# A change to a kernel

A Trainium2 kernel in raw Bass. Each change is traced through the code before it is run; then its result is given, and at the end why.

## The inputs

From the reference program:

~~~python
kernel_name = 'mk_adaln_ffn_d1_seqx_r8_d5fad7'
~~~

The reference program's inputs, by name, type and shape:

~~~text
x: float32 [16, 128, 128]
cond_64: float32 [16, 64]
mask_BxS_bf1: bool [16, 128]
L0_cond_g_norm: float32 [128]
L0_cond_Wq: float32 [128, 1024]
L0_cond_Wkv: float32 [128, 128]
L0_cond_q_scale: float32 [64]
L0_cond_k_scale: float32 [64]
L0_cond_null_attn_bias: float32 [16]
L0_cond_w0: float32 [1, 128]
L0_cond_b0: float32 [128]
L0_cond_g0: float32 [128]
L0_cond_w1: float32 [128, 128]
L0_cond_b1: float32 [128]
L0_cond_g1: float32 [128]
L0_cond_w2: float32 [128, 16]
L0_cond_b2: float32 [16]
L0_cond_Wout: float32 [1024, 128]
L0_cond_g_out: float32 [128]
L0_ffn_sg: float32 [352, 128]
L0_ffn_su: float32 [352, 128]
L0_ffn_sd: float32 [128, 352]
L0_ffn_rg: float32 [7, 352, 128]
L0_ffn_ru: float32 [7, 352, 128]
L0_ffn_rd: float32 [7, 128, 352]
L0_ffn_wr: float32 [7, 128]
L0_ffn_rb: float32 [7]
~~~

## The kernel

This version passes the check below. Parts that the changes do not touch are left out, as marked.

~~~python
from contextlib import ExitStack
import concourse.bass as bass
from concourse import mybir
ALU = mybir.AluOpType
ACT = mybir.ActivationFunctionType
AX_X = mybir.AxisListType.X
F32 = mybir.dt.float32
F32R = mybir.dt.float32r
I32 = mybir.dt.int32
U32 = mybir.dt.uint32
P = 128
# ... lines 12 to 18 stand in the diff
def adaln_ffn_kernel(nc: bass.Bass, x, cond, mask, g_norm, wq, wkv, q_scale, k_scale, null_bias, w0, b0, g0,
                     w1, b1, g1, w2, b2, wout, g_out, shared_gate, shared_up, shared_down, routed_gate, routed_up, routed_down, router_w, router_bias, out):
    NB, S, D = x.shape
    H = null_bias.shape[0]
    DH = cond.shape[1]
    HD = H * DH
    NE, I, _ = routed_gate.shape
# ... lines 26 to 44 stand in the diff
    E = NE + 1
    EARLY, LATE = range(4), range(4, NE + 1)
    TOP = 2
    ROUTED = (TOP * NB * S + NE * (P - 1)) // P
# ... lines 49 to 54 left out
    with ctx:
        def sb(name, shape, dt=F32):
            return ctx.enter_context(nc.sbuf_tensor(name, shape, dt))
        def sem(name):
            return ctx.enter_context(nc.semaphore(name))
        def shared(tile, at, *shape, parts=P):
            n = 1
            for k in shape:
                n *= k
            dims = " ".join(f"d{k}" for k in range(len(shape)))
            return tile[0:parts, at:at + n].rearrange(f"p ({dims}) -> p {dims}", **{f"d{k}": v for k, v in enumerate(shape)})
        bank = [ctx.enter_context(nc.psum_tensor(f"bank{i}", [P, 512], F32)) for i in range(8)]
# ... lines 67 to 72 left out
        xnT = sb("xnT", [P, NB * S])
        wq_sb = sb("wq_sb", [P, HD])
        wkv_sb = sb("wkv_sb", [P, 2 * DH])
        wo_sb = sb("wo_sb", [P, QT, D])
        gcol = sb("gcol", [P, 1])
        kq = sb("kq", [P, 3])
# ... lines 79 to 86 stand in the diff
        biasm = shared(biasm_space, 0, 2, H, KEYS)
        kdup = shared(biasm_space, 0, NB + 1, 2, DH)
        madd = sb("madd", [P, NB, KEYS])
        b2r = sb("b2r", [P, H])
# ... lines 91 to 99 left out
        qT = shared(q_space, 0, 2, QT * P)
# ... lines 101 to 104 left out
        sq = sb("sq", [P, QT * P])
# ... lines 106 to 108 left out
        rn = sb("rn", [P, 2, H])
        norm_in = sb("norm_in", [P, 2, 32])
        p_space = sb("p_space", [P, 2 * H * KEYS])
# ... lines 112 to 125 stand in the diff
        graw = tuple(shared(tile, at, 2, ICH, D, parts=IC) for tile, at in ((oT_space, 0), (oT_space, GRAW), (o_space, 2 * DRAW)))
        draw = tuple(shared(tile, at, DRAW) for tile, at in ((o_space, 0), (o_space, DRAW), (oT_space, 2 * GRAW)))
# ... lines 128 to 134 stand in the diff
        YT = xnT
        yh = sb("yh", [P, 2, P], F32R)
        yl = sb("yl", [P, 2, P], F32R)
        act_sb = shared(sq, 0, 2, I)
# ... lines 139 to 165 left out
        before = shared(q_space, 2 * P, P)
# ... lines 167 to 176 left out
        gor = sb("gor", [P, D])
        dma_x = [sem(f"dma_x{g}") for g in range(NB // 4)]
        dma_wq, dma_scales, dma_mask, dma_mlp0, dma_mlp, dma_rows, dma_null, dma_wo = (sem(n) for n in (
            "dma_wq", "dma_scales", "dma_mask", "dma_mlp0", "dma_mlp", "dma_rows", "dma_null", "dma_wo"))
# ... lines 181 to 197 stand in the diff
        sums_kept, sums_turned = sem("sums_kept"), sem("sums_turned")
        (rows_filled, rows_sent, sort_consts, load_made, ranks_made, table_made, row_index_made, send0_made, send1_made,
         tile_turned, dest_kept) = (sem(n) for n in (
             "rows_filled rows_sent sort_consts load_made ranks_made table_made row_index_made send0_made send1_made "
             "tile_turned dest_kept").split())
        rows_loaded = [sem(f"rows_loaded{m}") for m in range(RING)]
        result_sent = [sem(f"result_sent{m}") for m in range(RING)]
        result_loaded = [sem(f"result_loaded{g}") for g in range(NB // 4)]
        (mlp_normed, mlp_active, mlp_turned, mlp_kept, mlp_made, hrev_made, w_scaled, x_centred, x_squared, x_normed,
         x_turned, xT_kept, kv_made, k_kept, v_kept, kq_made, nullb_made, k_squared, k_normed, k_turned, kT_kept, kT_odd_kept, y_centred, y_squared, y_normed,
         y_turned, yT_kept, router_turned, router_kept, logits_made, gap_made, gap_exped) = (sem(n) for n in (
# ... lines 209 to 212 left out
        def spread(ap, n):
            return ap.unsqueeze(2).to_broadcast([ap.shape[0], ap.shape[1], n])
# ... lines 215 to 229 stand in the diff
                     "shared" if u - k < NB else "routed")
            for u in range(RING):
                single(u)
            with eng.Fori(0, NB // RING - 1) as i:
# ... lines 234 to 307 left out
        def _(pool):
            done = 0
            def own(ins):
                nonlocal done
                done += 1
                ins.then_inc(pool_step, 1)
                pool.wait_ge(pool_step, done)
            own(nc.gpsimd.memset(ident[:, :], 0.0))
            nc.gpsimd.affine_select(out=ident[:, :], in_=ident[:, :], compare_op=ALU.not_equal, fill=1.0, base=0,
                                    pattern=[[-1, P]], channel_multiplier=1).then_inc(const_made, 1)
            own(nc.gpsimd.memset(hsel[:, :, :], 1.0))
            own(nc.gpsimd.affine_select(out=hsel[:, :, :], in_=hsel[:, :, :], compare_op=ALU.is_ge, fill=0.0, base=0,
                                        pattern=[[2 * DH, QT // GROUPS], [-DH, P // GROUPS]], channel_multiplier=1))
            nc.gpsimd.affine_select(out=hsel[:, :, :], in_=hsel[:, :, :], compare_op=ALU.is_ge, fill=0.0, base=DH - 1,
                                    pattern=[[-2 * DH, QT // GROUPS], [DH, P // GROUPS]], channel_multiplier=-1).then_inc(const_made, 1)
            nc.gpsimd.iota(pos[:, :], pattern=[[0, 1]], base=P - 1, channel_multiplier=-1,
# ... lines 324 to 339 stand in the diff
            nc.gpsimd.iota(dest[:, :, :], pattern=[[NB * S, TOP], [S, NB]], base=0, channel_multiplier=1).then_inc(const_made, 1)
            nc.gpsimd.memset(row_index[:, :, :], 0).then_inc(const_made, 1)
            nc.gpsimd.memset(dest_ring[:, :], 0).then_inc(const_made, 1)
            nc.gpsimd.memset(tile_expert[:, :], 1).then_inc(const_made, 1)
            pool.wait_ge(dma_wq, 48)
            nc.gpsimd.tensor_scalar(wkv_sb[:, :], wkv_sb[:, :], gcol[:, 0:1], None, ALU.mult).then_inc(w_scaled, 1)
            nc.gpsimd.tensor_scalar(wq_sb[:, :], wq_sb[:, :], gcol[:, 0:1], None, ALU.mult).then_inc(w_scaled, 1)
            pool.wait_ge(w_scaled, 2)
            pool.wait_ge(dma_mask, 16)
            nc.gpsimd.tensor_scalar(madd[:, :, 0:S], mask_u8[:, :, :], 1.0, -NEG, ALU.subtract, ALU.mult).then_inc(mask_made, 1)
            def split_expert(e):
                for k in range(2):
                    pool.wait_ge(expert_kept, 2 * e + k + 1)
                    nc.gpsimd.tensor_copy(GH[:, e, k, :], whole[e % 2][:, k, :]).then_inc(expert_split, 1)
                    pool.wait_ge(expert_split, 4 * e + 2 * k + 1)
                    nc.gpsimd.tensor_tensor(GL[:, e, k, :], whole[e % 2][:, k, :], GH[:, e, k, :].bitcast(F32), ALU.subtract).then_inc(expert_split, 1)
# ... lines 356 to 391 stand in the diff
            nc.gpsimd.memset(run_up[:, :, :, :], 0.0).then_inc(sort_consts, 1)
            nc.gpsimd.memset(tiles_up[:, :, :], 0.0).then_inc(sort_consts, 1)
            pool.wait_ge(sort_consts, 3)
            nc.gpsimd.affine_select(out=before[:, :], in_=ones[:, :], compare_op=ALU.is_gt, fill=0.0, base=0,
                                    pattern=[[1, P]], channel_multiplier=-1).then_inc(sort_consts, 1)
            pool.wait_ge(sort_consts, 4)
            pool.wait_ge(y_normed, 2)
            nc.gpsimd.tensor_copy(send[0][:, :, 0:D], y_sb[:, :, :]).then_inc(send0_made, 1)
            pool.wait_ge(rows_filled, 16)
            pool.wait_ge(row_index_made, 1)
# ... lines 402 to 407 stand in the diff
            def send_result(r, m):
                pool.wait_ge(down_kept, r + (NB + 1))
                nc.gpsimd.indirect_dma_start(
                    out=result_dram[:, :], out_offset=bass.IndirectOffsetOnAxis(ap=dest_ring[:, m:m + 1], axis=0),
# ... lines 412 to 417 left out
        def keep_expert(act, e):
            for k in range(2):
                act.wait_ge(expert_turned, 3 * e + k + 1)
# ... lines 421 to 430 left out
        def _(act):
# ... lines 432 to 438 left out
            act.dma_start(mask_u8[:, :, :], bass.AP(mask.tensor, 0, [[0, P], [S, NB], [1, S]])).then_inc(dma_mask, 16)
            act.wait_ge(mlp_normed, 1)
            nc.scalar.activation(hA[:, :], hA[:, :], ACT.Silu).then_inc(mlp_active, 1)
            for g in range(NB // 4):
# ... lines 443 to 450 stand in the diff
            act.dma_start(router_sb[:, :], router_w).then_inc(dma_rows, 16)
            act.dma_start(wo_sb[:, :, :], wout.rearrange("(t p) n -> p t n", p=P)).then_inc(dma_wo, 16)
            keep_expert(act, 0)
            for g in range(NB // 4):
                act.wait_ge(x_turned, g + 1)
                nc.scalar.activation(xnT[:, g * 512:(g + 1) * 512], bank[g % 4][:, :], ACT.Copy).then_inc(xT_kept, 1)
# ... lines 457 to 463 stand in the diff
            act.wait_ge(dma_scales, 16 * SCALE_DMAS)
# ... lines 465 to 470 stand in the diff
                for k in range(2):
                    rows = slice(k * DH, (k + 1) * DH)
                    last = nc.scalar.activation(KB[rows, 4 * g:4 * g + 4, k, 0:S],
# ... lines 474 to 476 left out
            def square_y(k):
                b = slice(0, Y_FIRST) if k == 0 else slice(Y_FIRST, NB)
                act.wait_ge(y_centred, k + 1)
                nc.scalar.activation(y_squares[:, b, :], y_sb[:, b, :], ACT.Square).then_inc(y_squared, 1)
            def step(t, p, on):
                q = 1 - p
                def keep_q(c):
                    if on(0):
# ... lines 485 to 510 stand in the diff
                        act.wait_ge(p_turned, n + 1)
                        need(act, mixed, n - 1)
                        nc.scalar.activation(pT[:, c % 2, :], bank[turned_bank(t, c)][:, :], ACT.Copy).then_inc(p_kept, 1)
                def keep_sums():
# ... lines 515 to 543 stand in the diff
                if g == Y_FIRST // 4:
                    square_y(1)
                act.wait_ge(y_turned, g + 1)
                nc.scalar.activation(YT[:, g * 512:(g + 1) * 512], bank[g % 4][:, :], ACT.Copy).then_inc(yT_kept, 1)
            act.wait_ge(y_normed, 2)
            nc.scalar.activation(send[1][:, :, 0:D], y_sb[:, :, :], ACT.Copy).then_inc(send1_made, 1)
            act.wait_ge(gap_made, 1)
            nc.scalar.activation(share[:, 1, :], share[:, 3, :], ACT.Exp).then_inc(gap_exped, 1)
            def step(u, m, lap, kind):
                if kind(3):
                    n = u - 3
                    act.wait_ge(h_turned, n + 1)
                    need(act, down_made, n - 1)
                    nc.scalar.activation(hT[:, (m - 3) % 2, :], bank[4 + (m - 3) % 2][0:IC, 0:ICH * P],
                                         ACT.Copy).then_inc(hT_kept, 1)
                if kind(0):
                    need(act, up_made, u - 1)
                    if kind(0) == "shared":
                        src = YT[:, bass.ds(u * P, P)]
                    else:
                        act.wait_ge(tile_turned, u - (NB - 1))
                        src = bank[6][:, 0:P]
                    nc.scalar.activation(yh[:, m % 2, :], src, ACT.Copy).then_inc(yh_made, 1)
                if kind(1):
                    n = u - 1
                    act.wait_ge(gate_made, n + 1)
                    need(act, h_made, n - 1)
                    nc.scalar.activation(act_sb[:, (m - 1) % 2, :], bank[2 * ((m - 1) % 2)][:, 0:I], ACT.Silu).then_inc(silu_made, 1)
# ... lines 572 to 574 left out
        def _(dve):
            done = 0
            def own(ins):
                nonlocal done
                done += 1
# ... lines 580 to 587 stand in the diff
                    last = nc.vector.scalar_tensor_tensor(y, tmp, 1.5, y, ALU.add, ALU.mult)
# ... lines 589 to 591 left out
            def layer_norm_small(g):
# ... lines 593 to 597 left out
                nc.vector.tensor_tensor(hA[:, :], hA[:, :], mlp_r[:, g, :], ALU.mult).then_inc(mlp_normed, 1)
# ... lines 599 to 625 left out
            for g in range(NB // 4):
                dve.wait_ge(kv_made, g + 1)
                kv = bank[g % 4][:, :].rearrange("p (b n) -> p b n", b=4)
# ... lines 629 to 648 left out
            for g in range(0, NB // 4, 2):
                dve.wait_ge(k_turned, g + 1)
                for k in range(2):
                    rows = slice(k * DH, (k + 1) * DH)
# ... lines 653 to 657 left out
            for k in range(2):
                rows = slice(k * DH, (k + 1) * DH)
# ... lines 660 to 685 left out
            def gain_y(k):
                b = y_part(k)
                nc.vector.tensor_tensor(y_sb[:, b, :], y_sb[:, b, :], gor[:, :].unsqueeze(1).to_broadcast([P, b.stop - b.start, D]),
                                        ALU.mult).then_inc(y_normed, 1)
            def step(t, p, on):
                q = 1 - p
                def scores(c):
                    if on(1):
                        n = NCH * (t - 1) + c
                        dve.wait_ge(scored, n + 1)
                        dve.wait_ge(biasm_made, n + 1)
# ... lines 697 to 704 stand in the diff
                            last = nc.vector.scalar_tensor_tensor(Pb[:, q, h, :], src, rn[:, q, h:h + 1],
# ... lines 706 to 744 stand in the diff
                        def link(ins):
# ... lines 746 to 750 left out
                        sums = bank[7][:, P:2 * P].rearrange("p (j m) -> p j m", j=GROUPS)[:, :, 0:H // GROUPS]
                        link(nc.vector.tensor_scalar(norm_in[:, 0, 0:H].rearrange("p (i j r) -> p i j r", j=GROUPS, r=2),
# ... lines 753 to 776 stand in the diff
            nc.vector.tensor_copy(router_wT[:, 0:NE], bank[4][:, 0:NE]).then_inc(router_kept, 1)
# ... lines 778 to 780 left out
            for k in range(TOP):
                nc.vector.tensor_copy(send[k][:, :, DEST_AT].bitcast(I32), dest[:, k, :]).then_inc((send0_made, send1_made)[k], 1)
# ... lines 783 to 837 left out
            def step(u, m, lap, kind):
                if kind(0):
                    if kind(0) == "routed":
                        r = u - NB
                        dve.wait_ge(rows_loaded[m], 16 * (lap - NB // RING + 1))
                        src = bank[6][:, 0:P]
                    else:
                        src = YT[:, bass.ds(u * P, P)]
                    dve.wait_ge(yh_made, u + 1)
                    nc.vector.tensor_tensor(yl[:, m % 2, :], src, yh[:, m % 2, :].bitcast(F32), ALU.subtract).then_inc(yl_made, 1)
                    if kind(0) == "routed":
                        nc.vector.tensor_copy(share_of[:, bass.ds(r, 1)], rows_in[:, m, SHARE_AT:DEST_AT])
                        nc.vector.tensor_copy(dest_of[:, bass.ds(r, 1)], rows_in[:, m, DEST_AT:ROW].bitcast(U32)).then_inc(dest_kept, 1)
                if kind(1):
                    n, q = u - 1, (m - 1) % 2
                    dve.wait_ge(silu_made, n + 1)
                    dve.wait_ge(up_made, n + 1)
                    need(dve, h_turned, n - 1)
                    up = bank[2 * q + 1][:, 0:I]
                    if kind(1) == "shared":
                        ins = nc.vector.tensor_tensor(h_sb[:, q, 0:I], act_sb[:, q, :], up, ALU.mult)
                    else:
                        dve.wait_ge(dest_kept, n - NB + 1)
                        ins = nc.vector.scalar_tensor_tensor(h_sb[:, q, 0:I], act_sb[:, q, :], share_of[:, bass.ds(n - NB, 1)],
                                                             up, ALU.mult, ALU.mult)
                    ins.then_inc(h_made, 1)
                if kind(3):
                    n, q = u - 3, (m - 3) % RING
                    dve.wait_ge(down_made, n + 1)
                    if kind(3) == "shared":
                        xb = xs[:, bass.ds(n, 1), :].rearrange("p a d -> p (a d)")
                        nc.vector.tensor_tensor(xb, bank[7][:, 0:D], xb, ALU.add).then_inc(down_kept, 1)
                    else:
                        lap_n = lap - (1 if m < 3 else 0)
                        need(dve, result_sent[q], 16 * (lap_n - NB // RING))
                        nc.vector.tensor_copy(result[:, q, :], bank[7][:, 0:D])
                        nc.vector.tensor_copy(dest_ring[:, q:q + 1], dest_of[:, bass.ds(n - NB, 1)]).then_inc(down_kept, 1)
# ... lines 875 to 882 left out
        def _(pe):
            def turn(out, in_):
                n = in_.shape[0]
                return nc.tensor.transpose(out, in_, ident[0:n, 0:n])
            def mm(out, a, b, start, stop):
                return nc.tensor.matmul(out, a, b, start=start, stop=stop, skip_group_check=True)
# ... lines 889 to 932 left out
            pe.wait_ge(mlp_kept, 3)
# ... lines 934 to 939 stand in the diff
                    pe.wait_ge(k_normed, b // 4 + 1)
                if b == NB:
                    pe.wait_ge(kT_kept, 1)
                last = turn(bank[b // 4 % 4][:, (b % 4) * P:(b % 4 + 1) * P], kdup[:, b, :, :].rearrange("p a d -> p (a d)"))
                if b % 4 == 3 or b == NB:
# ... lines 945 to 993 stand in the diff
                        if at == 5:
                            need(pe, p_kept, n)
                        for k in range(HC):
                            last = turn(bank[at][:, k * P:(k + 1) * P], Pb[:, p, c * HC + k, 0:S])
                        last.then_inc(p_turned, 1)
                def mix(c):
# ... lines 1000 to 1029 stand in the diff
                                      sq[:, k * P:(k + 1) * P], i == 0, k >= QT - GROUPS)
                        last.then_inc(sumsq_made, 1)
                def turn_sums():
# ... lines 1033 to 1066 stand in the diff
                mix(0)
                turn_p(1)
# ... lines 1069 to 1071 left out
                turn_p(2)
                sum_squares()
# ... lines 1074 to 1083 stand in the diff
                pe.wait_ge(y_normed, 1 if batches.start == 0 else 2)
                for b in batches:
                    last = turn(bank[b // 4][:, (b % 4) * P:(b % 4 + 1) * P], y_sb[:, b, :])
# ... lines 1087 to 1101 left out
            def step(u, m, lap, kind):
# ... lines 1103 to 1111 left out
                if kind(1):
# ... lines 1113 to 1116 left out
                    for k, made in ((0, gate_made), (1, up_made)):
                        o = bank[2 * q + k][:, 0:I]
                        high, low = (w[:, bass.ds(e, 1), k, :].rearrange("p a i -> p (a i)") for w in (GH, GL))
# ... lines 1120 to 1157 left out
    for i, (shape, dtype) in enumerate(_OUTS):
# ... lines 1159 to 1164 left out
~~~

## The check

Each version is built for the chip and then run in the instruction-level simulator with its race detector on. The run must end, and the outputs must be finite and agree with the reference within bounds. A version can fail by a data race, a semaphore race, a deadlock, NaN or inf, wrong values, a read of memory that it has not written, or a refusal by the build. The simulator fills memory that was never written with NaN and refuses most reads of bytes that still belong to an earlier tile. The race detector takes semaphore waits and drains, with what follows from them, as order. Queue order serves between TensorE's matmuls and transposes, except in the row-tile case below; on another engine it does not order a compute instruction's write after an earlier compute instruction's read, whatever the distance. It also counts as data races, when nothing orders them, two engines on one PSUM bank and 32-partition quadrant, reads included; two matmuls from different row tiles of one tiling mode into one bank and quadrant; and two Pool instructions in which different Q7 cores both read or both write the same 16 partitions, the cores being counted from each operand's start partition. A wait on an engine's compute instruction covers its earlier compute instructions. Most reads of SBUF or PSUM bytes last written under another tensor's name are refused, padding included.

## Change 1, to the kernel above

~~~diff
--- before.py
+++ after.py
@@ -12,7 +12,7 @@
 NEG = -1e30
 EPS = 1e-5
 NORM_GUARD_SQ = 1e-24
-RSQRT_MAGIC = float(0x5F3759DF)
+RSQRT_MAGIC = 0x5F3759DF
 def need(eng, sem, value):
     if not isinstance(value, int) or value > 0:
         eng.wait_ge(sem, value)
@@ -26,19 +26,16 @@
     assert S == P and D == P and 2 * DH == P
     SCALE = 8.0
     KEYS = S + 1
-    VW = DH + 1
     HC = 4
     NCH = H // HC
     QT = HD // P
     HALF = QT // 2
     GROUPS = 4
-    STAGES = 4
-    PEEL = 4
-    Y_FIRST = NB - STAGES
+    STAGES = 3
+    Y_FIRST = NB - 4
     CHAIN = 11
-    CONSTS = 21
+    CONSTS = 20
     MLP0_DMAS, MLP_DMAS, ROW_DMAS, SCALE_DMAS, EXPERT_DMAS = 3, 5, 4, 5, 5
-    NULL_ROWS = 5 * H
     ICH = 3
     IC = P
     PAIR = 2 * P
@@ -79,8 +76,10 @@
         stat = sb("stat", [P, 8, 32])
         kraw = sb("kraw", [P, NB + 1, DH])
         KB = sb("KB", [P, NB, 2, KEYS])
-        V1 = sb("V1", [P, NB, VW])
-        NV = sb("NV", [NULL_ROWS, H, VW], F32R)
+        V = sb("V", [P, NB, DH])
+        vcol = sb("vcol", [P, 1])
+        vsel = sb("vsel", [P, QT, H])
+        null_out = sb("null_out", [H, D])
         bias = sb("bias", [P, H, KEYS])
         biasm_space = sb("biasm_space", [P, 2 * H * KEYS])
         BIASM_FREE = 2 * ICH * IC + 2 * ICH * P
@@ -112,14 +111,13 @@
         Pb = shared(p_space, 0, 2, H, KEYS)
         squares = shared(p_space, 0, NB, D)
         ksq = shared(p_space, H * KEYS, NB + 1, DH)
-        null_v = shared(biasm_space, (NB + 1) * 2 * DH, H, VW, parts=NULL_ROWS)
-        mx = sb("mx", [P, 2, H])
+        low = sb("low", [P, 2, H])
+        den = sb("den", [P, 2, H])
+        inv = sb("inv", [P, 2, H])
+        ints = sb("ints", [P, 2, H], I32)
         pT = sb("pT", [P, 2, HC * P])
-        pnT = sb("pnT", [NULL_ROWS, P], F32R)
-        pn3 = sb("pn3", [P, NULL_ROWS // H, H], F32R)
-        inv_den = sb("inv_den", [P, HC])
+        pnT = sb("pnT", [H, P])
         o_space = sb("o_space", [P, 2 * HD])
-        o_sb = shared(o_space, 0, 2, HD)
         oT_space = sb("oT_space", [P, 2 * QT * P])
         oT = shared(oT_space, 0, 2, QT * P)
         GRAW, DRAW = 2 * ICH * D, ICH * IC
@@ -128,7 +126,7 @@
         y_sb = xn
         y_squares = xnT[:, :].rearrange("p (b d) -> p b d", b=NB)
         send = (shared(p_space, 0, NB, ROW), shared(biasm_space, BIASM_FREE, NB, ROW))
-        whole = (shared(p_space, H * KEYS + (NB + 1) * DH, 2, I), shared(biasm_space, (NB + 1) * 2 * DH + H * VW, 2, I))
+        whole = (shared(p_space, H * KEYS + (NB + 1) * DH, 2, I), shared(biasm_space, (NB + 1) * 2 * DH, 2, I))
         GH = sb("GH", [P, E, 2, I], F32R)
         GL = sb("GL", [P, E, 2, I], F32R)
         DT = sb("DT", [IC, E, ICH, D])
@@ -181,17 +179,15 @@
         dma_expert = [sem(f"dma_expert{i}") for i in range(len(graw))]
         bias_stored, bias_loaded, out_stored = sem("bias_stored"), sem("bias_loaded"), sem("out_stored")
         const_made, pool_step, dve_step = (sem(n) for n in ("const_made", "pool_step", "dve_step"))
-        mask_made, null_made, null_split, pn_high, pn_split = (sem(n) for n in (
-            "mask_made", "null_made", "null_split", "pn_high", "pn_split"))
+        mask_made, null_made, null_turned, null_kept = (sem(n) for n in ("mask_made", "null_made", "null_turned", "null_kept"))
         expert_turned, expert_kept, expert_split, expert_low, expert_down = (sem(n) for n in (
             "expert_turned", "expert_kept", "expert_split", "expert_low", "expert_down"))
         q_made, q_kept, q_squared, sumsq_made, rnorm_step, rnorm_made = (sem(n) for n in (
             "q_made", "q_kept", "q_squared", "sumsq_made", "rnorm_step", "rnorm_made"))
-        biasm_made, scored, biased, maxed, shifted, exped = (sem(n) for n in (
-            "biasm_made", "scored", "biased", "maxed", "shifted", "exped"))
-        p_turned, p_kept, pn_turned, pn_kept, mixed, den_made, o_kept = (sem(n) for n in (
-            "p_turned", "p_kept", "pn_turned", "pn_kept", "mixed", "den_made", "o_kept"))
-        o_turned, oT_kept, y_made, y_kept = (sem(n) for n in ("o_turned", "oT_kept", "y_made", "y_kept"))
+        biasm_made, scored, biased, maxed, exped, inv_made, p_normed = (sem(n) for n in (
+            "biasm_made", "scored", "biased", "maxed", "exped", "inv_made", "p_normed"))
+        p_turned, p_kept, pn_turned, pn_kept, mixed, oT_kept, y_made, y_kept = (sem(n) for n in (
+            "p_turned", "p_kept", "pn_turned", "pn_kept", "mixed", "oT_kept", "y_made", "y_kept"))
         yh_made, yl_made, gate_made, up_made, silu_made, h_made, h_turned, hT_kept, down_made, down_kept, fin_made = (
             sem(n) for n in ("yh_made", "yl_made", "gate_made", "up_made", "silu_made", "h_made", "h_turned",
                              "hT_kept", "down_made", "down_kept", "fin_made"))
@@ -215,15 +211,10 @@
         def row(v, n=P):
             return bass.AP(v.tensor, v.offset, [[0, n], [1, v.shape[-1]]])
         def run_steps(eng, step):
-            for t in range(PEEL):
-                step(t, t % 2, lambda k, t=t: 0 <= t - k < NB)
-            with eng.Fori(0, (NB - PEEL) // 2) as i:
-                for p in range(2):
-                    step(2 * i + (PEEL + p), p, lambda k: True)
-            for t in range(NB, NB + STAGES):
+            for t in range(NB + STAGES):
                 step(t, t % 2, lambda k, t=t: 0 <= t - k < NB)
         def turned_bank(t, c):
-            return (5, 0, 1, 2)[c] if isinstance(t, int) and t == NB + 1 else 5
+            return (5, 0, 1, 2)[c] if t == NB + 1 else 5
         def run_tiles(eng, step):
             def single(u):
                 step(u, u % RING, u // RING, lambda k: None if not 0 <= u - k < TILES else
@@ -324,16 +315,15 @@
                            allow_small_or_imprecise_dtypes=True).then_inc(const_made, 1)
             nc.gpsimd.iota(iota7[:, :], pattern=[[1, NE]], base=0, channel_multiplier=0,
                            allow_small_or_imprecise_dtypes=True).then_inc(const_made, 1)
-            nc.gpsimd.memset(V1[:, :, DH:VW], 1.0).then_inc(const_made, 1)
+            nc.gpsimd.memset(vsel[:, :, :], 0.0).then_inc(const_made, 1)
             for d in draw:
                 nc.gpsimd.memset(d[:, I:ICH * IC], 0.0).then_inc(const_made, 1)
             nc.gpsimd.memset(KB[:, :, :, :], 0.0).then_inc(const_made, 1)
             nc.gpsimd.memset(hrevT[:, P:2 * P], NEG).then_inc(const_made, 1)
             nc.gpsimd.memset(fill_row[:, 0:DEST_AT], 0.0).then_inc(const_made, 1)
             nc.gpsimd.memset(madd[:, :, S:KEYS], 0.0).then_inc(const_made, 1)
-            nc.gpsimd.memset(null_v[:, :, DH:VW], 1.0).then_inc(const_made, 1)
-            nc.gpsimd.memset(NV[:, :, :].bitcast(F32), 0.0).then_inc(const_made, 1)
-            nc.gpsimd.memset(pn3[:, :, :].bitcast(F32), 0.0).then_inc(const_made, 1)
+            nc.gpsimd.memset(ints[:, 0, :], 1).then_inc(const_made, 1)
+            nc.gpsimd.memset(ints[:, 1, :], RSQRT_MAGIC).then_inc(const_made, 1)
             nc.gpsimd.memset(fill_row[:, DEST_AT:ROW].bitcast(I32), NOWHERE).then_inc(const_made, 1)
             nc.gpsimd.iota(iota_tile[:, :], pattern=[[1, ROUTED]], base=0, channel_multiplier=0,
                            allow_small_or_imprecise_dtypes=True).then_inc(const_made, 1)
@@ -356,36 +346,48 @@
                     pool.wait_ge(expert_split, 4 * e + 2 * k + 2)
             pool.wait_ge(mask_made, 1)
             split_expert(0)
-            pool.wait_ge(dma_null, 16)
+            pool.wait_ge(dma_null, 32)
             pool.wait_ge(const_made, CONSTS)
-            for at in (0, 2 * H, 4 * H):
-                rows = slice(at, at + H)
-                nc.gpsimd.affine_select(out=null_v[rows, :, :], in_=null_v[rows, :, :], compare_op=ALU.is_equal, fill=0.0,
-                                        base=0, pattern=[[-1, H], [0, VW]], channel_multiplier=1).then_inc(null_made, 1)
-            pool.wait_ge(null_made, 3)
+            for r in range(2):
+                rows = slice(r * DH, (r + 1) * DH)
+                nc.gpsimd.tensor_copy(vsel[rows, :, :].rearrange("p t h -> p (t h)")[:, r::H + 2],
+                                      vcol[rows, :].to_broadcast([DH, QT])).then_inc(null_made, 1)
+            pool.wait_ge(null_made, 2)
             for e in EARLY[1:]:
                 split_expert(e)
-            for at in (0, 2 * H, 4 * H):
-                rows = slice(at, at + H)
-                nc.gpsimd.tensor_copy(NV[rows, :, :], null_v[rows, :, :]).then_inc(null_split, 1)
-            rows = slice(2 * H, 3 * H)
-            pool.wait_ge(null_split, 3)
-            nc.gpsimd.tensor_tensor(NV[rows, :, :], null_v[rows, :, :], NV[rows, :, :].bitcast(F32), ALU.subtract).then_inc(null_split, 1)
             pool.wait_ge(nullb_made, 1)
-            pool.wait_ge(null_split, 4)
             pool.wait_ge(bias_loaded, 16)
             def step(t, p, on):
-                for c in range(NCH):
-                    heads = slice(c * HC, (c + 1) * HC)
-                    if on(1):
-                        pool.wait_ge(maxed, NCH * (t - 1) + c + 1)
-                        v = Pb[:, 1 - p, heads, :]
-                        nc.gpsimd.tensor_tensor(v, v, spread(mx[:, 1 - p, heads], KEYS),
-                                                ALU.subtract).then_inc(shifted, 1)
+                def add_mask(c):
                     if on(0):
+                        heads = slice(c * HC, (c + 1) * HC)
+                        if c == 0:
+                            need(pool, biased, NCH * (t - 1))
                         nc.gpsimd.tensor_tensor(biasm[:, p, heads, :], bias[:, heads, :],
-                                                madd[:, bass.ds(t, 1), :].to_broadcast([P, HC, KEYS]),
-                                                ALU.add).then_inc(biasm_made, 1)
+                                                madd[:, t:t + 1, :].to_broadcast([P, HC, KEYS]), ALU.add).then_inc(biasm_made, 1)
+                def square_q(c):
+                    if on(0):
+                        half = slice(c * HALF * P, (c + 1) * HALF * P)
+                        pool.wait_ge(q_kept, 2 * t + c + 1)
+                        need(pool, sumsq_made, t)
+                        nc.gpsimd.tensor_tensor(sq[:, half], qT[:, p, half], qT[:, p, half], ALU.mult).then_inc(q_squared, 1)
+                def norm_p(c, back):
+                    if on(back):
+                        b = t - back
+                        pool.wait_ge(inv_made, NCH * b + c + 1)
+                        heads = slice(c * HC, (c + 1) * HC)
+                        v = Pb[:, b % 2, heads, :]
+                        nc.gpsimd.tensor_tensor(v, v, spread(inv[:, b % 2, heads], KEYS), ALU.mult).then_inc(p_normed, 1)
+                add_mask(0)
+                square_q(0)
+                norm_p(NCH - 1, 2)
+                add_mask(1)
+                square_q(1)
+                norm_p(0, 1)
+                add_mask(2)
+                norm_p(1, 1)
+                add_mask(3)
+                norm_p(2, 1)
             run_steps(pool, step)
             pool.wait_ge(y_kept, NB)
             nc.gpsimd.memset(ones[:, :], 1.0).then_inc(sort_consts, 1)
@@ -402,6 +404,7 @@
             for k, made in ((0, send0_made), (1, send1_made)):
                 pool.wait_ge(made, 3)
                 for b in range(NB):
+                    need(pool, down_kept, min((k * NB + b) // 2, NB - 3))
                     nc.gpsimd.indirect_dma_start(
                         out=sent_dram[:, :], out_offset=bass.IndirectOffsetOnAxis(ap=row_index[:, k, b:b + 1], axis=0),
                         in_=send[k][:, b, :], in_offset=None).then_inc(rows_sent, 16)
@@ -443,8 +446,8 @@
                 b = slice(4 * g, 4 * g + 4)
                 act.wait_ge(x_centred, g + 1)
                 nc.scalar.activation(squares[:, b, :], xn[:, b, :], ACT.Square).then_inc(x_squared, 1)
-            act.dma_start(null_v[:, :, 0:DH], bass.AP(cond.tensor, cond[1, :].offset,
-                                                      [[0, NULL_ROWS], [0, H], [1, DH]])).then_inc(dma_null, 16)
+            for at in (0, DH):
+                act.dma_start(vcol[at:at + DH, :], cond[1, :].rearrange("(p a) -> p a", a=1)).then_inc(dma_null, 16)
             act.dma_start(nullb[:, :], row(null_bias)).then_inc(dma_rows, 16)
             act.dma_start(gor[:, :], row(g_out)).then_inc(dma_rows, 16)
             act.dma_start(rbr[:, :], row(router_bias)).then_inc(dma_rows, 16)
@@ -457,7 +460,7 @@
             for g in range(NB // 4):
                 act.wait_ge(k_kept, g + 1)
                 kv = bank[g % 4][:, :].rearrange("p (b n) -> p b n", b=4)
-                nc.scalar.activation(V1[:, 4 * g:4 * g + 4, 0:DH], kv[:, :, DH:2 * DH], ACT.Copy).then_inc(v_kept, 1)
+                nc.scalar.activation(V[:, 4 * g:4 * g + 4, :], kv[:, :, DH:2 * DH], ACT.Copy).then_inc(v_kept, 1)
             act.wait_ge(mlp_normed, 2)
             nc.scalar.activation(hA[:, :], hA[:, :], ACT.Silu).then_inc(mlp_active, 1)
             act.wait_ge(k_kept, NB // 4)
@@ -465,6 +468,8 @@
             nc.scalar.activation(ksq[:, :, :], kraw[:, :, :], ACT.Square).then_inc(k_squared, 1)
             for e in EARLY[1:]:
                 keep_expert(act, e)
+            act.wait_ge(null_turned, 1)
+            nc.scalar.activation(null_out[:, :], bank[7][0:H, 0:D], ACT.Copy).then_inc(null_kept, 1)
             act.wait_ge(kq_made, 1)
             for g in range(1, NB // 4, 2):
                 act.wait_ge(k_turned, g + 1)
@@ -485,26 +490,27 @@
                         half = slice(c * HALF * P, (c + 1) * HALF * P)
                         act.wait_ge(q_made, 2 * t + c + 1)
                         need(act, scored, NCH * (t - 1))
+                        if t >= 2:
+                            act.wait_ge(q_squared, 2 * (t - 1))
                         nc.scalar.activation(qT[:, p, half].rearrange("p (k s) -> p k s", k=HALF),
                                              bank[4][:, :].rearrange("p (k s) -> p k s", k=HALF)[:, :, ::-1], ACT.Copy).then_inc(q_kept, 1)
-                        act.wait_ge(q_kept, 2 * t + c + 1)
-                        need(act, sumsq_made, t)
-                        if isinstance(t, int) and t == 0:
-                            act.wait_ge(mask_made, 1)
-                        nc.scalar.activation(sq[:, half], qT[:, p, half], ACT.Square).then_inc(q_squared, 1)
-                def exp(c, back=1):
+                def exp(c, back):
                     if on(back):
-                        act.wait_ge(shifted, NCH * (t - back) + c + 1)
-                        v = Pb[:, q if back == 1 else p, c * HC:(c + 1) * HC, :]
-                        nc.scalar.activation(v, v, ACT.Exp).then_inc(exped, 1)
+                        b = t - back
+                        act.wait_ge(maxed, NCH * b + c + 1)
+                        for h in range(c * HC, (c + 1) * HC):
+                            v = Pb[:, b % 2, h, :]
+                            last = nc.scalar.activation(v, v, ACT.Exp, bias=low[:, b % 2, h:h + 1],
+                                                        accum_out=den[:, b % 2, h:h + 1])
+                        last.then_inc(exped, 1)
                 def prepare(k):
-                    if isinstance(t, int) and t < 2:
+                    if t < 2:
                         keep_expert(act, LATE[2 * t + k])
                 def keep_pn():
                     if on(2):
                         act.wait_ge(pn_turned, t - 1)
-                        need(act, mixed, NCH * (t - 2))
-                        nc.scalar.activation(pnT[:, :], bank[7][0:NULL_ROWS, 0:P], ACT.Copy).then_inc(pn_kept, 1)
+                        need(act, y_made, t - 2)
+                        nc.scalar.activation(pnT[:, :], bank[4][0:H, 0:P][:, ::-1], ACT.Copy).then_inc(pn_kept, 1)
                 def keep_pT(c):
                     if on(2):
                         n = NCH * (t - 2) + c
@@ -515,29 +521,29 @@
                     if on(0):
                         act.wait_ge(sumsq_made, t + 1)
                         nc.scalar.activation(sums_sb[:, :], bank[7][:, 0:P], ACT.Copy).then_inc(sums_kept, 1)
-                def keep_oT(c):
-                    if on(3):
-                        act.wait_ge(o_turned, 2 * (t - 3) + c + 1)
+                def keep_oT(g):
+                    if on(2):
+                        act.wait_ge(mixed, NCH * (t - 2) + 2 * (g + 1))
                         need(act, y_made, t - 3)
-                        nc.scalar.activation(oT[:, q, c * HALF * P:(c + 1) * HALF * P].rearrange("p (k s) -> p k s", k=HALF),
-                                             bank[4][:, :].rearrange("p (k s) -> p k s", k=HALF)[:, :, ::-1], ACT.Copy).then_inc(oT_kept, 1)
-                exp(3, back=2)
+                        nc.scalar.activation(oT[:, p, g * HALF * P:(g + 1) * HALF * P].rearrange("p (k s) -> p k s", k=HALF),
+                                             bank[6][:, :].rearrange("p (k s) -> p k s", k=HALF)[:, :, ::-1], ACT.Copy).then_inc(oT_kept, 1)
+                exp(3, 2)
+                if t == NB + 1:
+                    square_y(0)
                 keep_q(0)
                 keep_pT(0)
-                keep_pn()
                 prepare(0)
                 keep_q(1)
                 prepare(1)
-                exp(0)
+                exp(0, 1)
                 keep_pT(1)
-                if isinstance(t, int) and t == NB + 1:
-                    square_y(0)
-                exp(1)
+                keep_oT(0)
+                exp(1, 1)
                 keep_pT(2)
                 keep_sums()
                 keep_pT(3)
-                keep_oT(0)
-                exp(2)
+                exp(2, 1)
+                keep_pn()
                 keep_oT(1)
             run_steps(act, step)
             for g in range(NB // 4):
@@ -580,8 +586,10 @@
                 ins.then_inc(dve_step, 1)
                 dve.wait_ge(dve_step, done)
             def rsqrt(y, v, tmp, own):
-                own(nc.vector.tensor_scalar(tmp.bitcast(I32), v.bitcast(I32), 1, None, ALU.logical_shift_right))
-                own(nc.vector.tensor_scalar(y.bitcast(I32), tmp.bitcast(I32), -1.0, RSQRT_MAGIC, ALU.mult, ALU.add))
+                n = v.shape[1]
+                own(nc.vector.tensor_tensor(tmp.bitcast(I32), v.bitcast(I32), ints[:, 0, 0:1].to_broadcast([P, n]),
+                                            ALU.logical_shift_right))
+                own(nc.vector.tensor_tensor(y.bitcast(I32), ints[:, 1, 0:1].to_broadcast([P, n]), tmp.bitcast(I32), ALU.subtract))
                 for k in range(3):
                     own(nc.vector.tensor_tensor(tmp, y, y, ALU.mult))
                     own(nc.vector.scalar_tensor_tensor(tmp, tmp, -0.5, v, ALU.mult, ALU.mult))
@@ -697,8 +705,7 @@
                         if c == 0:
                             dve.wait_ge(rnorm_made, t)
                             need(dve, p_turned, NCH * (t - 2))
-                            need(dve, pn_split, t - 2)
-                            need(dve, shifted, NCH * (t - 2))
+                            need(dve, pn_turned, t - 2)
                         for k in range(HC):
                             h = c * HC + k
                             src = bank[2 * (c % 2) + k // 2][:, (k % 2) * KEYS:(k % 2 + 1) * KEYS]
@@ -706,39 +713,21 @@
                                                                   biasm[:, q, h, :], ALU.mult, ALU.add)
                         last.then_inc(biased, 1)
                         dve.wait_ge(biased, n + 1)
-                        nc.vector.tensor_reduce(mx[:, q, c * HC:(c + 1) * HC], Pb[:, q, c * HC:(c + 1) * HC, :],
-                                                AX_X, ALU.max).then_inc(maxed, 1)
+                        nc.vector.tensor_reduce(low[:, q, c * HC:(c + 1) * HC], Pb[:, q, c * HC:(c + 1) * HC, :],
+                                                AX_X, ALU.max, negate=True).then_inc(maxed, 1)
+                def invert(c, back):
+                    if on(back):
+                        b = t - back
+                        dve.wait_ge(exped, NCH * b + c + 1)
+                        heads = slice(c * HC, (c + 1) * HC)
+                        nc.vector.reciprocal(inv[:, b % 2, heads], den[:, b % 2, heads]).then_inc(inv_made, 1)
                 def prepare(k):
-                    if isinstance(t, int) and t < 2:
+                    if t < 2:
                         low_expert(LATE[2 * t + k])
-                def split_pn():
-                    if on(2):
-                        dve.wait_ge(exped, NCH * (t - 1))
-                        need(dve, pn_turned, t - 2)
-                        nc.vector.tensor_copy(pn3[:, 0, :], Pb[:, p, :, S]).then_inc(pn_high, 1)
-                        dve.wait_ge(pn_high, t - 1)
-                        nc.vector.tensor_copy(pn3[:, 2, :], pn3[:, 0, :].bitcast(F32))
-                        nc.vector.tensor_tensor(pn3[:, 4, :], Pb[:, p, :, S], pn3[:, 0, :].bitcast(F32),
-                                                ALU.subtract).then_inc(pn_split, 1)
-                def keep_o(c):
-                    if on(2):
-                        n = NCH * (t - 2) + c
-                        dve.wait_ge(mixed, n + 1)
-                        av = bank[6][:, 0:HC * VW].rearrange("p (h d) -> p h d", h=HC)
-                        need(dve, o_kept, n)
-                        nc.vector.reciprocal(inv_den[:, :], av[:, :, DH]).then_inc(den_made, 1)
-                        dve.wait_ge(den_made, n + 1)
-                        if isinstance(t, int) and t == 2:
-                            dve.wait_ge(expert_turned, 3 * E)
-                        if c == 0:
-                            need(dve, o_turned, 2 * (t - 3))
-                        nc.vector.tensor_tensor(o_sb[:, p, c * HC * DH:(c + 1) * HC * DH].rearrange("p (h d) -> p h d", h=HC),
-                                                av[:, :, 0:DH], spread(inv_den[:, :], DH), ALU.mult).then_inc(o_kept, 1)
                 def keep_y():
-                    if on(4):
-                        dve.wait_ge(y_made, t - 3)
-                        nc.vector.tensor_copy(y_sb[:, bass.ds(t - 4, 1), :].rearrange("p a d -> p (a d)"),
-                                              bank[7][:, 0:D]).then_inc(y_kept, 1)
+                    if on(3):
+                        dve.wait_ge(y_made, t - 2)
+                        nc.vector.tensor_copy(y_sb[:, t - 3, :], bank[7][:, 0:D]).then_inc(y_kept, 1)
                 def norms():
                     if on(0):
                         links = 0
@@ -753,24 +742,23 @@
                                                      sums.rearrange("p j (i r) -> p i j r", r=2), NORM_GUARD_SQ, None, ALU.max))
                         rsqrt(rn[:, p, :], norm_in[:, 0, 0:H], norm_in[:, 1, 0:H], link).then_inc(rnorm_made, 1)
                         assert links == CHAIN
-                split_pn()
-                if isinstance(t, int) and t == NB + 1:
+                if t == NB + 1:
                     centre_y(0)
                 scores(0)
+                invert(3, 2)
                 scores(1)
                 prepare(0)
                 prepare(1)
-                keep_o(0)
                 keep_y()
-                keep_o(1)
+                invert(0, 1)
                 scores(2)
-                keep_o(2)
+                invert(1, 1)
                 scores(3)
+                invert(2, 1)
                 norms()
-                keep_o(3)
-                if isinstance(t, int) and t == NB + 1:
+                if t == NB + 1:
                     scale_y(0)
-                if isinstance(t, int) and t == NB + 2:
+                if t == NB + 2:
                     gain_y(0)
             run_steps(dve, step)
             dve.wait_ge(router_turned, 1)
@@ -934,6 +922,12 @@
             turn(bank[7][0:H, 0:P], hrev[:, :]).then_inc(mlp_turned, 1)
             for n in EARLY[1:]:
                 expert(n)
+            pe.wait_ge(hrev_made, 1)
+            pe.wait_ge(null_made, 2)
+            pe.wait_ge(dma_wo, 16)
+            for k in range(QT):
+                last = mm(bank[7][0:H, 0:D], vsel[:, k, :], wo_sb[:, k, :], k == 0, k == QT - 1)
+            last.then_inc(null_turned, 1)
             pe.wait_ge(v_kept, NB // 4)
             for b in range(NB + 1):
                 if b < NB and b % 4 == 0:
@@ -945,49 +939,45 @@
                     last.then_inc(k_turned, 1)
             def step(t, p, on):
                 q = 1 - p
-                if isinstance(t, int) and t > NB:
-                    pe.wait_ge(y_kept, t - 4)
                 def scores(c):
                     if on(1):
                         n = NCH * (t - 1) + c
                         pe.wait_ge(q_kept, 2 * t)
-                        if isinstance(t, int) and t == 1 and c == 0:
+                        if n == 0:
                             pe.wait_ge(kT_kept, NB // 8 + 1)
                             pe.wait_ge(kT_odd_kept, NB // 8)
                         need(pe, biased, n - 1)
                         for k in range(2):
                             tile = 2 * c + k
                             last = mm(bank[2 * (c % 2) + k][:, 0:2 * KEYS], qT[:, q, tile * P:(tile + 1) * P],
-                                      KB[:, bass.ds(t - 1, 1), :, :].rearrange("p a k n -> p (a k n)"), True, True)
+                                      KB[:, t - 1, :, :].rearrange("p k n -> p (k n)"), True, True)
                         last.then_inc(scored, 1)
                 def queries(c):
                     if on(0):
-                        if isinstance(t, int) and t == 0 and c == 0:
+                        if t == 0 and c == 0:
                             pe.wait_ge(expert_down, len(EARLY))
+                        need(pe, q_kept, 2 * t + c)
                         if c == 0:
-                            need(pe, oT_kept, 2 * (t - 3))
-                        else:
-                            pe.wait_ge(q_kept, 2 * t + 1)
+                            need(pe, pn_kept, t - 2)
                         for k in range(HALF):
                             tile = c * HALF + k
                             last = mm(bank[4][:, k * P:(k + 1) * P], wq_sb[:, tile * P:(tile + 1) * P],
-                                      xnT[:, bass.ds(t * P, P)], True, True)
+                                      xnT[:, t * P:(t + 1) * P], True, True)
                         last.then_inc(q_made, 1)
                 def prepare(k):
-                    if isinstance(t, int) and t < 2:
+                    if t < 2:
                         expert(LATE[2 * t + k])
                 def turn_pn():
                     if on(2):
-                        pe.wait_ge(pn_split, t - 1)
-                        need(pe, rnorm_made, min(t, NB) if isinstance(t, int) else t)
-                        turn(bank[7][0:NULL_ROWS, 0:P], pn3[:, :, :].rearrange("p a h -> p (a h)").bitcast(F32)).then_inc(pn_turned, 1)
+                        pe.wait_ge(p_normed, NCH * (t - 1))
+                        pe.wait_ge(q_kept, 2 * min(t + 1, NB))
+                        need(pe, pn_kept, t - 2)
+                        turn(bank[4][0:H, 0:P], Pb[:, p, :, S]).then_inc(pn_turned, 1)
                 def turn_p(c):
                     if on(2):
                         n = NCH * (t - 2) + c
-                        pe.wait_ge(exped, n + 1)
-                        if isinstance(n, int) and n == 0:
-                            pe.wait_ge(null_split, 4)
-                            pe.wait_ge(dma_wo, 16)
+                        pe.wait_ge(p_normed, n + 1)
+                        if n == 0:
                             pe.wait_ge(expert_low, 2 * len(LATE))
                             pe.wait_ge(expert_down, E)
                         at = turned_bank(t, c)
@@ -1000,30 +990,28 @@
                     if on(2):
                         n = NCH * (t - 2) + c
                         pe.wait_ge(p_kept, n + 1)
-                        pe.wait_ge(pn_kept, t - 1)
-                        need(pe, o_kept, n)
-                        mm(bank[6][:, 0:HC * VW], pnT[:, :],
-                           NV[:, c * HC:(c + 1) * HC, :].rearrange("p h d -> p (h d)"), True, False)
-                        for k in range(HC):
-                            last = mm(bank[6][:, k * VW:(k + 1) * VW], pT[:, c % 2, k * P:(k + 1) * P],
-                                      V1[:, bass.ds(t - 2, 1), :].rearrange("p a d -> p (a d)"), False, k == HC - 1)
+                        if c % 2 == 0:
+                            need(pe, oT_kept, 2 * (t - 2) + c // 2)
+                        for r in range(2):
+                            last = mm(bank[6][r * DH:(r + 1) * DH, (c % 2) * 2 * P:(c % 2 + 1) * 2 * P], V[:, t - 2, :],
+                                      pT[:, c % 2, :].rearrange("p (k r s) -> p r k s", k=2, r=2)[:, r, :, :], True, True)
                         last.then_inc(mixed, 1)
                 def project():
-                    if on(4):
-                        if not isinstance(t, int) or t - 2 < NB:
-                            pe.wait_ge(pn_kept, t - 1)
-                        pe.wait_ge(oT_kept, 2 * (t - 3))
+                    if on(3):
+                        pe.wait_ge(oT_kept, 2 * (t - 2))
+                        pe.wait_ge(pn_kept, t - 2)
+                        pe.wait_ge(null_kept, 1)
+                        need(pe, rnorm_made, min(t, NB))
                         for k in range(QT):
-                            last = mm(bank[7][:, 0:D], oT[:, p, k * P:(k + 1) * P], wo_sb[:, k, :], k == 0, k == QT - 1)
-                        last.then_inc(y_made, 1)
+                            mm(bank[7][:, 0:D], oT[:, q, k * P:(k + 1) * P], wo_sb[:, k, :], k == 0, False)
+                        mm(bank[7][:, 0:D], pnT[:, :], null_out[:, :], False, True).then_inc(y_made, 1)
                 def sum_squares():
                     if on(0):
                         pe.wait_ge(q_squared, 2 * t + 2)
-                        if isinstance(t, int) and t == 0:
-                            pe.wait_ge(hrev_made, 1)
-                        need(pe, y_kept, t - 3)
-                        if not isinstance(t, int) or t >= 2:
-                            pe.wait_ge(pn_kept, t - 1)
+                        need(pe, y_kept, t - 2)
+                        pe.wait_ge(hrev_made, 1)
+                        pe.wait_ge(null_kept, 1)
+                        need(pe, rnorm_made, t)
                         for k in range(QT):
                             i, j = divmod(k, GROUPS)
                             last = mm(bank[7][j * (P // GROUPS):(j + 1) * (P // GROUPS), 0:P], hsel[:, i, :],
@@ -1033,34 +1021,20 @@
                     if on(0):
                         pe.wait_ge(sums_kept, t + 1)
                         turn(bank[7][:, P:2 * P], sums_sb[:, :]).then_inc(sums_turned, 1)
-                def turn_o(c):
-                    if on(3):
-                        if c == 0:
-                            pe.wait_ge(o_kept, NCH * (t - 2))
-                            pe.wait_ge(q_kept, 2 * t + 2 if not isinstance(t, int) or t < NB else 2 * NB)
-                        need(pe, oT_kept, 2 * (t - 3) + c)
-                        for k in range(HALF):
-                            tile = c * HALF + k
-                            last = turn(bank[4][:, k * P:(k + 1) * P], o_sb[:, q, tile * P:(tile + 1) * P])
-                        last.then_inc(o_turned, 1)
-                if isinstance(t, int) and t == NB + 1:
-                    for c in range(NCH - 1):
+                if t == NB + 1:
+                    for c in range(NCH):
                         turn_p(c)
                     turn_pn()
-                    turn_p(NCH - 1)
                     mix(0)
                     mix(1)
                     project()
-                    turn_o(0)
                     mix(2)
                     mix(3)
-                    turn_o(1)
                     return
                 scores(0)
                 queries(0)
                 turn_p(0)
                 scores(1)
-                turn_pn()
                 prepare(0)
                 queries(1)
                 prepare(1)
@@ -1074,10 +1048,9 @@
                 scores(3)
                 mix(2)
                 turn_p(3)
-                turn_o(0)
                 turn_sums()
+                turn_pn()
                 mix(3)
-                turn_o(1)
             run_steps(pe, step)
             turn(bank[4][:, 0:NE], router_sb[:, :]).then_inc(router_turned, 1)
             for batches in (range(Y_FIRST), range(Y_FIRST, NB)):
~~~

### Trace

1. The hunks in order.
   - `RSQRT_MAGIC` becomes an int.
   - `STAGES` 4→3, `CONSTS` 21→20, `Y_FIRST = NB - 4`.
   - `V`, `vcol`, `vsel`, `null_out` replace `V1`, `NV`. `low`, `den`, `inv`, `ints` replace `mx`, `pn3`, `inv_den`. `null_v` and `o_sb` go, and `whole[1]` moves.
   - Semaphores are renamed, and `run_steps` is fully unrolled.
   - Pool: constants, `vsel`, `add_mask`, `square_q`, `norm_p`, and a throttle on row sends.
   - ACT: `vcol` DMAs, `null_out`, `exp` with bias and accumulator, `keep_pn` from bank 4, `keep_oT` from bank 6.
   - DVE: integer `rsqrt`, `invert`, `keep_y` a stage earlier.
   - PE: null product, `mix` straight into transposed form, `project` a stage earlier in bank 7. The top-of-step `y_kept` wait goes.

2. Constants. The memsets of `null_v`, `NV` and `pn3` leave, and two on `ints` arrive; the `vsel` memset replaces that of `V1`. 21 - 3 + 2 = 20, which agrees with `CONSTS`. DVE reads `ints` in `rsqrt`; its first const wait is among left-out lines, so that order is not judged.

3. `vsel`. `turned_bank` and `NCH` imply H = 16, QT = 8, HALF = 4. The slice `r::H + 2` of 128 flat elements gives r, r+18, …, r+126: eight, at head 2t+r. `wait_ge(dma_null, 32)` covers both DMAs, and `const_made` covers the memset. PE waits `null_made` 2 and `dma_wo` 16. `null_out[h]` is then head h's null value times its rows of `wo_sb`. This is sound.

4. Layout in `mix`. Chunk c puts head 4c+2k+r at partitions 64r, columns (c%2)*256 + k*128 of bank 6, i.e. tile 2c+k. `keep_oT(g)` waits `mixed` at 4(t-2)+2(g+1) and flips s, undoing the flip of `qT`. `pnT` is flipped likewise. All products use 128 rows, so no row tiles differ; column tiles in disjoint partitions are allowed. Each product has start=True and nothing accumulates, so the bits, which the Trainium skill's PSUM page says are cleared without data, do no harm. `mix(0)` waits `oT_kept` 2(t-2), and `mix(2)` one more, which closes bank 6.

5. `square_q` on Pool. `sq` is read by PE in the previous step; `need(pool, sumsq_made, t)` closes that. ACT's rewrite of `qT[p]` waits `q_squared` 2(t-1), covering batch t-2. The old ACT wait on `mask_made` moves with the writer: Pool itself waits `mask_made` 1 before its loop.

6. Is there a cycle among the engines? In a middle step t, ACT opens with `exp(3, 2)`, needing `maxed` from step t-1. DVE's `scores(0)` needs masks made in step t-1, then `invert(3, 2)` needs that exp. Pool's `norm_p(3, 2)` follows, then `square_q(1)`, which feeds `sum_squares`. DVE's `invert(0, 1)` needs `exp(0, 1)`, behind `keep_q(1)` and `keep_pT(0)`, the latter fed by p_normed values of step t-1. `exp(2, 1)` waits on `scores(2)`, then `keep_pT(3)`, whose `turn_p(3)` needs only `norm_p(3, 2)`. No cycle appears. `down_kept` NB-3 is reached at u = NB-1, still a shared tile, so the send throttle does not close one either.

7. Bank 4. `turn_pn` waits `q_kept` 2*min(t+1, NB), and the next `queries(0)` waits `pn_kept` t-2 under its own t. `pnT` is single, and `keep_pn` waits `y_made` t-2, which is batch t-3's projection. These close.

8. Banks 0 to 2 at t = NB+1. `turn_p(1)` writes bank 0, last read by DVE `scores(2)` in step NB. It waits `p_normed` 4(NB-1)+2, from `inv_made` of `invert(1, 1)`, issued after `scores(2)` on DVE. A wait on a compute instruction covers earlier compute instructions of that engine, so this holds; `turn_p(3)` into bank 2 rests on the last exp, which follows `scores(3)`.

9. Bank 7, ordinary steps. `project` writes columns 0:D; `keep_y` reads them (`nc.vector.tensor_copy(y_sb[:, t - 3, :], bank[7][:, 0:D])`). For t < NB, `sum_squares` waits `need(pe, y_kept, t - 2)`, so the following `project` is covered. `rnorm_made` covers the DVE read of the sums.

10. Bank 7, tail. Question: with `on(0)` false from t = NB, what orders `project` behind the preceding `keep_y`? The removed line was `pe.wait_ge(y_kept, t - 4)` for t > NB.
    - t = NB+1, batch NB-2. The prior read is `keep_y` in DVE step NB. PE has waited `p_normed` up to 4NB; this rests on `invert(0, 1)` of step NB, issued after that `keep_y`. Closed.
    - t = NB+2, batch NB-1. The prior read is `keep_y` in DVE step NB+1, of batch NB-2, which raises `y_kept` to NB-1. In PE step NB+2 only `project` runs: it waits `oT_kept` 2NB, `pn_kept` NB, `null_kept` 1, `rnorm_made` NB.

11. Does any of those carry DVE's step NB+1 read? `rnorm_made` NB came in step NB-1. `pn_kept` NB comes from ACT `keep_pn`, which waited `pn_turned` NB and `y_made` NB-1; both are PE increments. `oT_kept` 2NB waited `mixed` 4NB and `y_made` NB-2. ACT's other DVE waits in that step are `maxed` and, for `square_y(0)`, `y_centred`; both precede `keep_y`. Pool's `norm_p(3, 2)` waits `inv_made` of `invert(3, 2)`, and DVE issues that before `keep_y`. PE's `mix(2)` and `mix(3)` wait only `p_kept` and `oT_kept`. The three unprinted calls of the loop body have to include `scores(2)`, `mix(1)` and `project()`, each printed as a definition. Nothing orders the DVE read before the PE write.

12. The pair is a DVE read of bank 7, columns 0:128, all partitions, against PE matmuls starting a new group there. The Trainium skill's PSUM page makes TensorE write with VectorE read of one bank and quadrant a collision. It is absent of order on every schedule, so a detector working from waits sees it even if DVE happens to finish first.

13. Remaining: `whole[1]` at (NB+1)*128 lies beyond `kdup`; Pool's own `expert_split` wait precedes its biasm write there. `oT` is first written at t = 2 behind `mixed`, after PE waited `expert_down` E. No certain build refusal or wrong value was found. The forecast is a data race on bank 7 between `keep_y` of step NB+1 and `project` of step NB+2.

Verdict before the run: it fails with a data race (chance of passing: 8 in 100).

### Result

The version failed with a data race.

~~~text
PsumBankConflict: PSUM bank conflict (core 0): PE WRITE(bank7) and the earlier DVE READ(bank7) both use PSUM bank 7, partitions 0-31, and nothing orders them: the earlier instruction is DVE instruction #701 and engine PE is only synchronized with DVE instructions through #700.
Prior Instruction I-3349 : DVE TensorCopy wait:S[y_made]>=15 out=[dt.float32@xn_set+1792:[[2048, 128], [1, 128]]] in=[dt.float32@bank7_set:[[512, 128], [1, 128]]]  update:S[y_kept]++1
Current Instruction I-5631 :  PE Matmult wait:S[rnorm_made]>=16 out=[dt.float32@bank7_set:[[512, 128], [1, 128]]] in=[dt.float32@wo_sb_set:[[1024, 128], [1, 128]], dt.float32@oT_space_set+1024:[[2048, 128], [1, 128]]] start_tensor_calc=True stop_tensor_calc=False tile_size=(128, 128) tile_position=(0, 0) 
~~~

## Trying a fix

Steps 10 and 11 found it: DVE #701 is step 17's `keep_y` (`y_made` 15, `xn_set+1792`, batch 14), and PE's matmul is step 18's `project` (`rnorm_made` 16). A repair must supply `y_kept` 15, which is `t - 3`, inside `project`.

~~~diff
--- before.py
+++ after.py
@@ -1003,4 +1003,5 @@
                         pe.wait_ge(null_kept, 1)
                         need(pe, rnorm_made, min(t, NB))
+                        need(pe, y_kept, t - 3)
                         for k in range(QT):
                             mm(bank[7][:, 0:D], oT[:, q, k * P:(k + 1) * P], wo_sb[:, k, :], k == 0, False)
~~~

The new wait asks for the copy that DVE issues in step t-1, after the projection of step t-1, so it closes both tail steps and no cycle. In ordinary steps the earlier `sum_squares` wait already asks for the same count. The remaining risk is a fault hidden behind this one, in the row sends throttled by `down_kept` or in left-out lines of the tile phase, since the run stopped before them. Chance of passing: 86 in 100.

The patched version passed the check.

The run confirms that `need(pe, y_kept, t - 3)` removes the race and that no later fault fails the check; the patched version was not run on a chip. It cures the fault and adds no more order than the bank needs. The text before the patch is too strict in saying that the wait must stand inside `project`: a wait for `y_kept` 15 at the top of PE's step 18 would order the pair as well.

## Why change 1 failed

The rule that decides the case is that a TensorE write and an earlier VectorE read in one PSUM bank and 32-partition quadrant must be ordered by semaphore waits or drains, or by what follows from them. It comes from the check, and the Trainium skill's PSUM page agrees: a TensorE write beside a VectorE read in one bank and quadrant is a collision that hardware does not arbitrate.

In the passing kernel `pe.wait_ge(y_kept, t - 4)` for t > NB protected the tail. If the two accesses overlap on a chip, that page gives a collision error and mostly wrong data for the reader (not run).

The trace in hindsight. Steps 10 and 11 decided it: they named the read, the write and the removed `y_kept` wait, and the message confirms the pair. Step 11 guessed the three left-out calls of the loop body, and step 9 leans on where `project` stands there; the failing pair does not, since step NB+2 has only `project`. Step 10 passed over t = NB, where `on(0)` is false too; that `project` is ordered, since it waits `rnorm_made` NB, which DVE raises in step NB-1 after that step's `keep_y`. Step 6 says too much with "needs only": `turn_p(3)` also waits `p_kept` and stands behind `scores(3)` and `mix(2)` in PE's queue. What these wait for themselves comes earlier on ACT than `keep_pT(3)`, or from DVE's `scores(1)` and before; that no cycle exists is borne out by the patched version, which has one wait more and ran to its end. Step 2 left the first DVE wait for `ints` open. The patched version passing the simulator leaves no checker fault in what the trace left open; it settles nothing about the chip.

To carry over. When a pipeline stage is removed and an explicit wait for the drain steps goes with it, recheck the last steps: a wait inside a stage that is switched off there no longer orders the next write of a shared PSUM bank after the previous read.
